# A change to a kernel

A Trainium2 kernel in raw Bass. Each change is traced through the code before it is run; then its result is given, and at the end why.

## The inputs

From the reference program:

~~~python
kernel_name = 'mk_sandwich_d2_jaxref_r8_4a3301'
~~~

The reference program's inputs, by name, type and shape:

~~~text
L0_attn_x: float32 [2, 1024, 128]
L0_attn_Wq: float32 [512, 128]
L0_attn_Wk: float32 [512, 128]
L0_attn_Wv: float32 [1024, 128]
L0_ffn_gate_w: float32 [8, 128]
L0_ffn_w1: float32 [8, 128, 128]
L0_ffn_b1: float32 [8, 128]
L0_ffn_w2: float32 [8, 128, 128]
L0_ffn_b2: float32 [8, 128]
L0_ffn_w3: float32 [8, 128, 128]
L0_ffn_b3: float32 [8, 128]
L0_ffn_sw1: float32 [256, 128]
L0_ffn_sw2: float32 [256, 128]
L0_ffn_sw3: float32 [128, 256]
L1_attn_Wq: float32 [128, 128]
L1_attn_bq: float32 [128]
L1_attn_Wk: float32 [128, 128]
L1_attn_bk: float32 [128]
L1_attn_Wv: float32 [128, 128]
L1_attn_bv: float32 [128]
L1_attn_Wo: float32 [128, 128]
L1_attn_bo: float32 [128]
L1_ffn_wqkv: float32 [2, 128, 1536]
L1_ffn_q_scale: float32 [2, 64]
L1_ffn_k_scale: float32 [2, 64]
L1_ffn_wo: float32 [2, 512, 128]
L1_ffn_ln_g: float32 [2, 128]
L1_ffn_ln_b: float32 [2, 128]
L1_ffn_w1: float32 [2, 128, 682]
L1_ffn_b1: float32 [2, 682]
L1_ffn_w2: float32 [2, 341, 128]
L1_ffn_b2: float32 [2, 128]
~~~

## The kernel

This version passes the check below. Parts that the changes do not touch are left out, as marked.

~~~python
from contextlib import ExitStack
import concourse.bass as bass
from concourse import mybir
F32 = mybir.dt.float32
BF16 = mybir.dt.bfloat16
U32 = mybir.dt.uint32
ALU = mybir.AluOpType
ACT = mybir.ActivationFunctionType
AX_X = mybir.AxisListType.X
P = 128
D = 128
BATCH, SEQ = 2, 1024
TOK = BATCH * SEQ
TILES = TOK // P
QT = SEQ // P
CH = 512
NCH = TOK // CH
# ... lines 18 to 20 left out
PAIRS = H0 // 2
E0, HE, I0 = 8, 128, 256
H1, HD1 = 16, 8
GROUPS = H1 // 4
STRIP = 32
DEPTH, H2, HD2, WIN = 2, 8, 64, 64
INNER = H2 * HD2
QK = 8.0
HID = int(D * 4 * 2 / 3)
ARENA = 15360
NPB = 4
class Chain:
    def __init__(self, eng, sem, base=0):
        self.eng, self.sem, self.base, self.n = eng, sem, base, 0
# ... lines 35 to 39 left out
    def step(self, ins):
        self.link(ins)
        self.settle()
def build(nc, a, out, UNTIL=4):
    with ExitStack() as ctx:
        def sb(name, shape, dt=F32):
            return ctx.enter_context(nc.sbuf_tensor(name, shape, dt))
        def sem(name):
            return ctx.enter_context(nc.semaphore(name))
        x_sb = sb("x_sb", [P, TILES, D])
        xn = sb("xn", [P, TILES, D])
        xT = sb("xT", [P, TOK])
        yT = sb("yT", [P, TOK])
        ident = sb("ident", [P, P])
# ... lines 54 to 58 left out
        ps = ctx.enter_context(nc.psum_tensor("ps", [P, 8, CH], F32))
        q_st = sb("q_st", [P, SEQ])
        k_st = sb("k_st", [P, SEQ])
        v_st = sb("v_st", [P, QT, 256])
        probs = sb("probs", [P, NPB, SEQ])
        probsT = sb("probsT", [P, 2, QT, CH])
        negmax = sb("negmax", [P, 2 * STRIP])
        rowsum = sb("rowsum", [P, 2 * STRIP])
        rrow = sb("rrow", [P, 2 * STRIP])
# ... lines 68 to 75 stand in the diff
        def carve(at, *shape):
            n = 1
            for x in shape:
                n *= x
            v = arena[:, at:at + n]
            if len(shape) > 1:
                names = "abcd"[:len(shape)]
                v = v.rearrange(f"p ({' '.join(names)}) -> p {' '.join(names)}",
                                **{c: x for c, x in zip(names[1:], shape[1:])})
            return v, at + n
        fnat, at = carve(0, 30, P)
        gnat = sb("gnat", [STRIP, P])
        fT, at = carve(at, E0 + 1, 3, P)
        swT, at = carve(at, 6, P)
# ... lines 90 to 92 left out
        sel_f, at = carve(at, E0, 2, P)
        sel_f = sel_f[0:STRIP]
        sel, at = carve(at, (E0 + 1) * P)
# ... lines 96 to 101 left out
        e_sel = work2[0:STRIP, 2304:2560].bitcast(BF16).rearrange("p (s n c) -> p s n c", s=2, n=2)
        ws = probsT[:, :, :, :].rearrange("p a k c -> p (a k) c")
        e_xs, e_mask, e_h, e_t3, e_t = (ws[:, 2 * i:2 * i + 2, :] for i in range(5))
        e_sg, e_sh = ws[:, 10:12, :], ws[:, 12:14, :]
        gw = probs[:, 0, :].rearrange("p (n t e) -> p n t e", t=TILES, e=E0)
# ... lines 107 to 127 stand in the diff
        M1 = [(0, P), (P, P), (2 * P, HID - 2 * P)]
        SUB = P // WIN
        w4qkv = work2[:, :].rearrange("p (l n) -> p l n", l=DEPTH)
        w4o = w0v[:, 0:4, :].rearrange("p s c -> p (s c)").rearrange("p (l n c) -> p l n c", l=DEPTH, c=P)
        b4 = sb("b4", [P, DEPTH, 9])
# ... lines 133 to 135 left out
        rot_c, at = carve(0, TILES, 2, HD2)
        rot_s, at = carve(at, TILES, 2, HD2)
        base_c, at = carve(at, QT, 2, HD2)
        base_s, at = carve(at, QT, 2, HD2)
        mask_f, at = carve(at, 2, P)
        hT, at = carve(at, WIN + TOK)
        l_qkv, at = carve(at, 3 * INNER)
        l_o, at = carve(at, 4, P)
        l_up, at = carve(at, 2 * HID)
        l_down, at = carve(at, 3, P)
        w4up, at = carve(at, DEPTH, 2 * HID)
        w4down, at = carve(at, DEPTH, 3, P)
        qk_scale, at = carve(at, DEPTH, 2, HD2)
        hq, at = carve(at, 2, P)
        hv, at = carve(at, 2, P + WIN)
# ... lines 151 to 174 left out
        s_ld_c = sem("s_ld_c")
        s_ld_z = sem("s_ld_z")
# ... lines 177 to 182 left out
        s_xT = sem("s_xT")
# ... lines 184 to 230 left out
        s_e_x3 = sem("s_e_x3")
        s_e_h = sem("s_e_h")
        s_e_t3 = sem("s_e_t3")
# ... lines 234 to 248 stand in the diff
        s_c_negmax = sem("s_c_negmax")
        s_c_exp = sem("s_c_exp")
        s_c_transA = sem("s_c_transA")
        s_c_transB = sem("s_c_transB")
        s_c_evA = sem("s_c_evA")
        s_c_evB = sem("s_c_evB")
        s_c_pv = sem("s_c_pv")
        s_c_o = sem("s_c_o")
        s_c_rr = sem("s_c_rr")
        s_c_rrp = sem("s_c_rrp")
        s_c_rT = sem("s_c_rT")
        s_c_bc = sem("s_c_bc")
        s_c_oT = sem("s_c_oT")
        s_c_bp = sem("s_c_bp")
        s_c_by = sem("s_c_by")
# ... lines 264 to 306 left out
        s_f_a = sem("s_f_a")
        s_f_ge = sem("s_f_ge")
        s_f_u = sem("s_f_u")
# ... lines 310 to 315 stand in the diff
            for b in range(BATCH):
                sp.dma_start(x_sb[:, b * QT:(b + 1) * QT, :],
                             a["L0_attn_x"][b].rearrange("(t p) d -> p t d", p=P)).then_inc(s_ld_x, 16)
            sp.dma_start(ident[:, :], a["c_ident"]).then_inc(s_ld_w0, 16)
            sp.dma_start(wnat[:, 0:4, :], a["L0_attn_Wq"].rearrange("(n p) d -> p n d", p=P)).then_inc(s_ld_w0, 16)
            sp.dma_start(wnat[:, 4:8, :], a["L0_attn_Wk"].rearrange("(n p) d -> p n d", p=P)).then_inc(s_ld_w0, 16)
            sp.dma_start(wnat[:, 8:16, :], a["L0_attn_Wv"].rearrange("(n p) d -> p n d", p=P)).then_inc(s_ld_w0, 16)
            for i, w in enumerate(("L0_ffn_w1", "L0_ffn_w2", "L0_ffn_w3")):
                sp.dma_start(fnat[:, 8 * i:8 * i + 8, :], a[w].rearrange("e h d -> h e d")).then_inc(s_ld_f, 16)
            sp.dma_start(fnat[:, 24:26, :], a["L0_ffn_sw1"].rearrange("(n p) d -> p n d", p=P)).then_inc(s_ld_f, 16)
            sp.dma_start(fnat[:, 26:28, :], a["L0_ffn_sw2"].rearrange("(n p) d -> p n d", p=P)).then_inc(s_ld_f, 16)
            sp.dma_start(fnat[:, 28:30, :], a["L0_ffn_sw3"].rearrange("d (n i) -> d n i", n=2)).then_inc(s_ld_f, 16)
            for i, w in enumerate(("L0_ffn_gate_w", "L0_ffn_b1", "L0_ffn_b2", "L0_ffn_b3")):
# ... lines 329 to 336 stand in the diff
            sp.dma_start(b3o[:, :], a["L1_attn_bo"].rearrange("(d o) -> d o", o=1)).then_inc(s_ld_c, 16)
            sp.wait_ge(s_ld_z, 1)
            for j in range(4):
# ... lines 340 to 352 stand in the diff
            sp.dma_start(mask_f, a["c_mask"]).then_inc(s_ld_r, 16)
            sp.dma_start(w4up[:, :, :], a["L1_ffn_w1"].rearrange("l d n -> d l n")).then_inc(s_ld_d, 16)
            for l in range(DEPTH):
                for m, (r, n) in enumerate(M1):
                    sp.dma_start(w4down[0:n, l, m, :], a["L1_ffn_w2"][l, r:r + n, :]).then_inc(s_ld_d, 16)
                    for part in range(2):
                        sp.dma_start(b4[0:n, l, 3 * part + m:3 * part + m + 1],
                                     a["L1_ffn_b1"][l, HID * part + r:HID * part + r + n]
                                     .rearrange("(d o) -> d o", o=1)).then_inc(s_ld_d, 16)
                for m, w in enumerate(("L1_ffn_b2", "L1_ffn_ln_g", "L1_ffn_ln_b")):
                    sp.dma_start(b4[:, l, 6 + m:7 + m], a[w][l].rearrange("(d o) -> d o", o=1)).then_inc(s_ld_d, 16)
                for m, w in enumerate(("L1_ffn_q_scale", "L1_ffn_k_scale")):
                    sp.dma_start(qk_scale[:, l, m, :], a[w][l].partition_broadcast(P)).then_inc(s_ld_d, 16)
            sp.wait_ge(s_res, UNTIL)
            for b in range(BATCH):
                sp.dma_start(out[b].rearrange("(t p) d -> p t d", p=P),
                             x_sb[:, b * QT:(b + 1) * QT, :]).then_inc(s_out, 16)
            sp.wait_ge(s_out, 16 * BATCH)
# ... lines 371 to 382 left out
        def _(pe):
# ... lines 384 to 423 left out
            def a_proj_v(b, m):
                pe.wait_ge(s_a_q, m)
                for half, done in ((0, s_a_projv0), (1, s_a_projv1)):
                    if half:
                        pe.wait_ge(s_a_k, m)
                    for i in range(4):
                        kt = 4 * half + i
# ... lines 431 to 439 left out
            with pe.Fori(0, PAIRS) as p:
                for b in range(BATCH):
                    n0 = 2 * NU * p + NU * b
                    m = 2 * p + b
                    def scores(u):
                        r, qt = R0 * (u // QT), u % QT
                        if u == 0:
                            pe.wait_ge(s_a_q, m + 1)
                            pe.wait_ge(s_a_k, m + 1)
                            pe.wait_ge(s_a_v0, m + 1)
                        elif u == 1:
                            pe.wait_ge(s_a_v1, m + 1)
                        else:
                            pe.wait_ge(s_a_exp, n0 + u - 1)
                        for n in range(2):
                            ins = pe.matmul(ps[:, 2 * (u % 2) + n, :], q_st[r:r + R0, qt * P:(qt + 1) * P],
                                            k_st[r:r + R0, n * CH:(n + 1) * CH], start=True, stop=True)
                        ins.then_inc(s_a_scores, 1)
# ... lines 458 to 572 left out
                    if k >= 1:
                        down(k - 1)
                down(2 * NCH - 1)
# ... lines 576 to 629 stand in the diff
                        pe.wait_ge(s_c_evA, n0 + u + 1)
                        for kt in range(min(4, qt + 1)):
                            ins = pe.transpose(ps[:, 4, kt * P:(kt + 1) * P],
# ... lines 633 to 692 stand in the diff
            with pe.Fori(0, DEPTH) as l:
                T0 = TILES * l
                def proj_qk(t, par):
# ... lines 696 to 704 left out
                def step(t, par):
# ... lines 706 to 817 left out
        def _(dve):
            ch = Chain(dve, s_dve)
# ... lines 820 to 835 left out
            def norm_out(k):
# ... lines 837 to 841 left out
                for t in range(TILES):
                    ch.link(dve.tensor_scalar(xn[:, t, :], ps[:, t // 4, (t % 4) * P:(t % 4 + 1) * P],
                                              mv[:, t, 0:1], rstd[:, t:t + 1], ALU.subtract, ALU.mult))
# ... lines 845 to 854 stand in the diff
            dve.sem_inc(s_a_oadd, 1)
            dve.wait_ge(s_ld_x, 16 * BATCH)
            norm_in(0)
            for g, dst in enumerate((w0q[:, 0:4, :], w0k[:, 0:4, :], w0v[:, 0:2, :], w0v[:, 2:4, :])):
                dve.wait_ge(s_w0p, g + 1)
                ch.link(dve.tensor_copy(dst, ps[:, 4 + g, :].rearrange("p (n c) -> p n c", n=dst.shape[1])))
            ch.settle()
# ... lines 862 to 884 left out
            dve.memset(yT[:, :], 0.0).then_inc(s_a_ozero, 1)
            def a_evac_k(m):
                dve.wait_ge(s_a_projk, m)
                dve.tensor_copy(k_st[:, :].rearrange("p (n c) -> p n c", n=2), ps[:, 2:4, :]).then_inc(s_a_k, 1)
# ... lines 889 to 895 left out
            with dve.Fori(0, PAIRS) as p:
                for b in range(BATCH):
# ... lines 898 to 904 left out
                    def rrecip(u):
                        dve.wait_ge(s_a_exp, n0 + u + 1)
                        dve.reciprocal(rrow[:, u:u + 1], rowsum[:, u:u + 1]).then_inc(s_a_rrow, 1)
# ... lines 908 to 966 left out
            dve.sem_inc(s_G, 1)
# ... lines 968 to 977 left out
            with dve.Fori(0, E0 // 2) as i:
# ... lines 979 to 987 left out
                for k in range(2 * NCH):
# ... lines 989 to 999 left out
                    dve.scalar_tensor_tensor(out=e_t[:, k % 2, :], in0=ps[:, 7, :], scalar=e_b[:, s, 1:2],
                                             in1=e_t3[:, k % 2, :], op0=ALU.add, op1=ALU.mult)\
# ... lines 1002 to 1004 left out
                    if k == NCH + 1:
                        e_weights(0, 2 * i + 2, s_e_wA)
            norm_out(1)
# ... lines 1008 to 1031 stand in the diff
                        dve.wait_ge(s_c_scores, n0 + u + 1)
                        if u >= 2:
                            dve.wait_ge(s_c_exp, n0 + u - 1)
                        dve.sem_inc(s_c_go, 1)
                        s2 = ps[:, 2 * (u % 2):2 * (u % 2) + 2, :].rearrange("p n c -> p (n c)")[:, 0:w]
                        dve.tensor_tensor_reduce(c_sb[:, u % 2, 0:w], s2, c_T[:, j, SEQ - w:SEQ], 1.0, -3.0e38,
                                                 ALU.add, ALU.max, cmax[:, u:u + 1]).then_inc(s_c_bias, 1)
                        dve.wait_ge(s_c_bias, n0 + u + 1)
                        dve.tensor_scalar(negmax[:, u:u + 1], cmax[:, u:u + 1], -1.0, None, ALU.mult)\
                           .then_inc(s_c_negmax, 1)
                    def copy_out(u):
                        j, qt = u % 4, u // 4
                        if qt >= 4:
                            dve.wait_ge(s_c_transB, h0 + u - CU // 2 + 1)
                            dve.tensor_copy(c_pT[:, qt % 2, j, 4:qt + 1, :],
                                            ps[:, 5, 0:(qt - 3) * P].rearrange("p (k c) -> p k c", c=P))\
                               .then_inc(s_c_evB, 1)
                    for u in range(CU):
# ... lines 1050 to 1063 stand in the diff
            ch.link(dve.tensor_copy(ident_b[:, :], ident[:, :]))
            ch.link(dve.memset(hT[:, :], 0.0))
            ch.link(dve.memset(d_kT[:, :, :, :], 0.0))
            dve.wait_ge(s_ld_r, 16 * 3)
            ch.link(dve.tensor_copy(mask_b, mask_f[:, 1:2, :].to_broadcast([P, TILES, P])))
            ch.settle()
# ... lines 1070 to 1073 left out
            dve.wait_ge(s_xT, NCH * 4)
            dve.sem_inc(s_d_init, 1)
            PER_LAYER = 42
            with dve.Fori(0, DEPTH) as l:
# ... lines 1078 to 1102 left out
                dve.sem_inc(s_d_wst, 1)
# ... lines 1104 to 1130 left out
                def step(t, par):
                    n = T0 + t
                    if exists(t, 2):
                        rotate(t + 2, par)
                    if exists(t, -1):
                        dve.wait_ge(s_d_pt, n)
                        dve.tensor_copy(d_pT[:, :, :].rearrange("p h c -> p (h c)"),
                                        ps[:, 4:6, :].rearrange("p n c -> p (n c)")).then_inc(s_d_pT, 1)
                    if exists(t, 0):
                        dve.wait_ge(s_d_s, n + 1)
                        dve.tensor_reduce(d_nm[:, par, :], ps[:, 6:8, :].rearrange("p n (h c) -> p (n h) c", c=P),
                                          AX_X, ALU.max).then_inc(s_d_nm, 1)
                        dve.wait_ge(s_d_nm, n + 1)
                        dve.tensor_scalar(d_nm8[:, par, :], d_nm[:, par, :], -QK, None, ALU.mult)\
                           .then_inc(s_d_nm8, 1)
                    if exists(t, -2):
                        dve.wait_ge(s_d_w, n - 1)
                        z = xT[:, bass.ds((t - 2) * P, P)]
                        dve.tensor_tensor(z, ps[:, 3, 0:P], z, ALU.add).then_inc(s_d_z, 1)
                    if exists(t, 3):
                        copy_hq(t + 3, 1 - par)
                    if exists(t, 1):
                        copy_hv(t + 1, 1 - par)
                    if exists(t, 0):
                        dve.wait_ge(s_d_e, n + 1)
                        dve.reciprocal(d_rr[:, par, :], d_sum[:, par, :]).then_inc(s_d_rr, 1)
# ... lines 1157 to 1202 left out
        def _(act):
# ... lines 1204 to 1223 left out
            with act.Fori(0, PAIRS) as p:
                for b in range(BATCH):
                    n0 = 2 * NU * p + NU * b
                    m = 2 * p + b
                    def soft(u):
                        act.wait_ge(s_a_negmax, n0 + u + 1)
                        if u >= NPB:
                            act.wait_ge(s_a_trans, 2 * (n0 + u - NPB) + 2)
                        s2 = ps[:, 2 * (u % 2):2 * (u % 2) + 2, :].rearrange("p n c -> p (n c)")
                        act.activation(probs[:, u % NPB, :], s2, ACT.Exp, bias=negmax[:, u:u + 1],
                                       accum_out=rowsum[:, u:u + 1]).then_inc(s_a_exp, 1)
# ... lines 1235 to 1250 left out
            act.activation(gw[:, 1], gw[:, 0], ACT.Exp).then_inc(s_gexp, 1)
            for k in range(2 * NCH):
# ... lines 1253 to 1258 left out
                if k >= 3 and k % 2 == 1:
                    c = k // 2 - 1
                    act.wait_ge(s_sh_z, c + 1)
                    act.copy(yT[:, c * CH:(c + 1) * CH], ps[:, 4 + c % 2, :]).then_inc(s_sh_y, 1)
            act.wait_ge(s_sh_z, NCH)
            act.copy(yT[:, (NCH - 1) * CH:NCH * CH], ps[:, 4 + (NCH - 1) % 2, :]).then_inc(s_sh_y, 1)
            for g in range(NCH):
                act.wait_ge(s_gTp, g + 1)
                act.copy(gT[:, g * CH:(g + 1) * CH], ps[0:STRIP, 6 + g % 2, :]).then_inc(s_gT, 1)
            with act.Fori(0, E0 // 2) as i:
                n0 = 2 * NCH * i
                def mask(k):
# ... lines 1271 to 1273 left out
                    act.copy(e_mask[:, k % 2, :], ps[:, 2, :]).then_inc(s_e_mask, 1)
                mask(0)
                for k in range(2 * NCH):
# ... lines 1277 to 1279 left out
                    act.activation(e_h[:, k % 2, :], ps[:, 3 + k % 2, :], ACT.Silu,
                                   bias=e_b[:, k // NCH, 0:1]).then_inc(s_e_h, 1)
            norm_out(1)
# ... lines 1283 to 1299 stand in the diff
                    m = 2 * g + b
                    h0 = CU // 2 * m
                    def soft(u):
                        qt = u // 4
                        w = (qt + 1) * P
                        act.wait_ge(s_c_negmax, n0 + u + 1)
                        if u >= NPB:
                            v = u - NPB
                            if v // 4 >= 4:
# ... lines 1309 to 1316 stand in the diff
                        act.wait_ge(s_c_transA, n0 + u + 1)
# ... lines 1318 to 1340 stand in the diff
                               bias=bias_y[:, 0:1]).then_inc(s_c_yc, 1)
            act.wait_ge(s_c_yc, NCH)
            act.sem_inc(s_y[2], 1)
            norm_out(2)
            norm_in(3)
            with act.Fori(0, DEPTH) as l:
# ... lines 1347 to 1351 left out
                def step(t, par):
                    n = T0 + t
                    if exists(t, 0):
                        act.wait_ge(s_d_qkt, n + 1)
                        act.copy(d_qT, ps[:, 4, :].rearrange("p (m c) -> p m c", m=4)).then_inc(s_d_qT, 1)
                        act.copy(d_kT[:, par, :, :], ps[:, 5, :].rearrange("p (m c) -> p m c", m=4))\
                           .then_inc(s_d_kT, 1)
                    if exists(t, 2):
                        square(t + 2, par)
                    if exists(t, 0):
                        act.wait_ge(s_d_vp, n + 1)
                        act.copy(d_va[:, par, :], ps[:, 2, :])
                        act.copy(d_vs[:, par, :], ps[:, 3, :]).then_inc(s_d_v, 1)
                        act.wait_ge(s_d_nm8, n + 1)
                        for h in range(H2):
                            ins = act.activation(d_p[:, par, h, :], ps[:, 6 + h // 4, (h % 4) * P:(h % 4 + 1) * P],
                                                 ACT.Exp, bias=d_nm8[:, par, h:h + 1], scale=QK,
                                                 accum_out=d_sum[:, par, h:h + 1])
                        ins.then_inc(s_d_e, 1)
                    if exists(t, -1):
                        act.wait_ge(s_d_o, n)
                        act.copy(d_o[:, 1 - par, :, :], ps[:, 2, :].rearrange("p (m c) -> p m c", m=4))\
                           .then_inc(s_d_oT, 1)
# ... lines 1375 to 1378 left out
                act.activation(sd[:, :], mv[:, :, 1], ACT.Sqrt, bias=eps_c[:, 0:1]).then_inc(s_f_sd, 1)
                for g in range(NCH):
                    act.wait_ge(s_f_xp, NCH * l + g + 1)
                    act.activation(yT[:, g * CH:(g + 1) * CH], ps[:, 4 + g, :], ACT.Identity,
                                   bias=l_b[:, 8:9], scale=l_b[:, 7:8]).then_inc(s_f_yT, 1)
                for c in range(NCH):
                    for m, (r, n) in enumerate(M1):
# ... lines 1386 to 1389 left out
                        act.activation(gbuf[0:n, c % 2, m, :], ps[0:n, m, :], ACT.Gelu,
                                       bias=l_b[0:n, 3 + m:4 + m]).then_inc(s_f_ge, 1)
            norm_out(3)
        @block.gpsimd
        def _(pool):
# ... lines 1395 to 1405 left out
            pool.sem_inc(s_e_y, 2)
            pool.wait_ge(s_sh_y, NCH)
            with pool.Fori(0, E0 // 2) as i:
                for k in range(2 * NCH):
                    c = k % NCH
                    y = yT[:, c * CH:(c + 1) * CH]
                    pool.wait_ge(s_e_t, 2 * NCH * i + k + 1)
                    pool.wait_ge(s_e_y, 2 * NCH * i + k + 2)
# ... lines 1414 to 1433 stand in the diff
                def unit_norm(t, par):
                    n = T0 + t
                    kq = d_kq[par]
                    pool.wait_ge(s_d_m, n + 1)
                    pool.tensor_tensor(kq, d_mA[:, par, :], d_mB[:, par, :], ALU.add).then_inc(s_d_add, 1)
# ... lines 1439 to 1445 left out
                def step(t, par):
                    if exists(t, 2):
                        unit_norm(t + 2, par)
                    if exists(t, 0):
                        v = d_p[:, par, :, :]
                        pool.wait_ge(s_d_rr, T0 + t + 1)
                        pool.tensor_tensor(v, v, d_rr[:, par, :].unsqueeze(2).to_broadcast([P, H2, P]), ALU.mult)\
                            .then_inc(s_d_p, 1)
# ... lines 1454 to 1456 left out
def _constants():
    import numpy as np
    f = np.float32
    c = {"c_ident": np.eye(128, dtype=f)}
    e, part, r = np.meshgrid(np.arange(E0), np.arange(2), np.arange(STRIP), indexing="ij")
    pick = np.where(part == 0, (r < 24) & (r % 8 == e), r == 24 + e).astype(f)
    c["c_sel"] = np.ascontiguousarray(np.broadcast_to(pick.transpose(2, 0, 1)[..., None], (STRIP, E0, 2, P)))
    c["c_iota8"] = np.ascontiguousarray(np.broadcast_to(np.arange(E0, dtype=f), (P, TILES, E0)))
# ... lines 1465 to 1471 stand in the diff
    pos = np.arange(SEQ, dtype=f)
    angle = pos[:, None] * (f(1.0) / np.power(f(10000.0), half / f(HD2)))[None, :]
    base = (half + f(0.4 * HD2)) / f(1.4 * HD2)
    scale = np.power(base[None, :], ((pos - SEQ // 2) / f(WIN // 2))[:, None])
    cos, sin = np.cos(angle), np.sin(angle)
    both = lambda u, v: np.concatenate([u, v], axis=1)
# ... lines 1478 to 1484 left out
_INS = [
# ... lines 1486 to 1496 left out
    "L0_ffn_b1",
    "L0_ffn_b2",
    "L0_ffn_b3",
# ... lines 1500 to 1510 stand in the diff
    "L1_ffn_w2",
    "L1_ffn_b1",
    "L1_ffn_b2",
# ... lines 1514 to 1532 left out
~~~

## The check

Each version is built for the chip and then run in the instruction-level simulator with its race detector on. The run must end, and the outputs must be finite and agree with the reference within bounds. A version can fail by a data race, a semaphore race, a deadlock, NaN or inf, wrong values, a read of memory that it has not written, or a refusal by the build. The simulator fills memory that was never written with NaN and refuses most reads of bytes that still belong to an earlier tile. The race detector takes semaphore waits and drains, with what follows from them, as order. Queue order serves between TensorE's matmuls and transposes, except in the row-tile case below; on another engine it does not order a compute instruction's write after an earlier compute instruction's read, whatever the distance. It also counts as data races, when nothing orders them, two engines on one PSUM bank and 32-partition quadrant, reads included; two matmuls from different row tiles of one tiling mode into one bank and quadrant; and two Pool instructions in which different Q7 cores both read or both write the same 16 partitions, the cores being counted from each operand's start partition. A wait on an engine's compute instruction covers its earlier compute instructions. Most reads of SBUF or PSUM bytes last written under another tensor's name are refused, padding included.

## Change 1, to the kernel above

~~~diff
--- before.py
+++ after.py
@@ -68,8 +68,8 @@
         wq_st = sb("wq_st", [P, P])
         wk_st = sb("wk_st", [P, P])
         wv_st = sb("wv_st", [P, 256])
-        w0q = sb("w0q", [P, PAIRS + 1, P])
-        w0k = sb("w0k", [P, PAIRS + 1, P])
+        w0qk = sb("w0qk", [P, 2, PAIRS + 1, P])
+        w0q, w0k = w0qk[:, 0, :, :], w0qk[:, 1, :, :]
         w0v = sb("w0v", [P, PAIRS + 1, 256])
         wnat = probsT[:, 0, :, :].rearrange("p k (n c) -> p (k n) c", c=P)[:, 0:16, :]
         arena = sb("arena", [P, ARENA])
@@ -107,21 +107,27 @@
         gmax = sb("gmax", [P, TILES])
         gsum = sb("gsum", [P, TILES])
         top_i = sb("top_i", [P, TILES, E0], U32)
-        nat3 = sb("nat3", [P, 3, P])
-        w3 = sb("w3", [P, GROUPS + 1, 3, P])
+        nat3 = sb("nat3", [P, 4, P])
+        b3n = sb("b3n", [P, 3])
         w3o = sb("w3o", [P, GROUPS, P])
-        b3 = sb("b3", [P, GROUPS + 1, 3])
         b3o = sb("b3o", [P, 1])
-        c_w = sb("c_w", [P, 3, P])
-        c_b = sb("c_b", [P, 3])
         bias_y = sb("bias_y", [P, 1])
-        slopes = sb("slopes", [P, H1])
+        slopes = sb("slopes", [P, H1 + 4])
         rel = sb("rel", [P, SEQ])
         sel_q = sb("sel_q", [STRIP, QT, P])
+        v_nat = sb("v_nat", [P, TILES, P])
+        scr = nc.dram_tensor("c_parts", (2, 3, BATCH, P, SEQ), BF16, kind="Internal").ap()
+        c_qs = [q_st[:, :].bitcast(BF16).rearrange("p (c n) -> p c n", c=2),
+                yT[:, 0:SEQ].bitcast(BF16).rearrange("p (c n) -> p c n", c=2)]
+        c_ks = [k_st[:, :].bitcast(BF16).rearrange("p (c n) -> p c n", c=2),
+                yT[:, SEQ:TOK].bitcast(BF16).rearrange("p (c n) -> p c n", c=2)]
+        c_v = v_st[:, :, :].rearrange("p a b -> p (a b)").rearrange("p (b k c) -> p b k c", b=2, k=QT)
         c_sb, at = carve(0, 2, SEQ)
         c_T, at = carve(at, 4, SEQ)
-        oT, at = carve(at, GROUPS, TOK)
-        c_o, at = carve(at, 1, SEQ)
+        c_part = arena[:, at:at + 6 * SEQ].bitcast(BF16).rearrange("p (w b n c) -> p w b n c", w=2, b=2, n=3)
+        oT0, at = carve(at, GROUPS, SEQ)
+        oT1, at = carve(at, GROUPS + 1, SEQ)
+        c_o = w0qk[:, :, :, :].rearrange("p a b c -> p (a b c)")[:, 0:SEQ]
         c_rT = sb("c_rT", [STRIP, P])
         cmax = sb("cmax", [P, STRIP])
         c_pT = probsT[:, :, :, :].rearrange("p a k c -> p a (k c)").rearrange("p a (j k q) -> p a j k q", j=4, k=QT)
@@ -234,15 +240,19 @@
         s_e_x2 = sem("s_e_x2")
         s_e_t = sem("s_e_t")
         s_e_y = sem("s_e_y")
-        s_c_wst = sem("s_c_wst")
-        s_c_pad = sem("s_c_pad")
         s_c_go = sem("s_c_go")
-        s_c_projq = sem("s_c_projq")
-        s_c_projk = sem("s_c_projk")
+        s_c_proj = sem("s_c_proj")
+        s_c_qe = sem("s_c_qe")
+        s_c_ke = sem("s_c_ke")
+        s_c_kr = sem("s_c_kr")
+        s_c_pq = sem("s_c_pq")
+        s_c_pk = sem("s_c_pk")
+        s_c_scr = sem("s_c_scr")
+        s_c_st = [sem(f"s_c_st{b}") for b in range(BATCH)]
         s_c_projv = sem("s_c_projv")
-        s_c_q = sem("s_c_q")
-        s_c_k = sem("s_c_k")
         s_c_v = sem("s_c_v")
+        s_c_vz = sem("s_c_vz")
+        s_c_vst = sem("s_c_vst")
         s_c_T = sem("s_c_T")
         s_c_scores = sem("s_c_scores")
         s_c_bias = sem("s_c_bias")
@@ -310,6 +320,8 @@
         s_f_y = sem("s_f_y")
         s_f_z = sem("s_f_z")
         s_d_init = sem("s_d_init")
+        STACK = 16 * 24
+        CU = 4 * QT
         block = ctx.enter_context(nc.Block())
         @block.sync
         def _(sp):
@@ -329,8 +341,10 @@
                 sp.dma_start(gnat[8 * i:8 * i + 8, :], a[w]).then_inc(s_ld_f, 16)
             sp.dma_start(sel_f[:, :, :, :], a["c_sel"]).then_inc(s_ld_f, 16)
             sp.dma_start(iota8[:, :, :], a["c_iota8"]).then_inc(s_ld_f, 16)
-            for i, w in enumerate(("L1_attn_Wq", "L1_attn_Wk", "L1_attn_Wv")):
+            for i, w in enumerate(("L1_attn_Wq", "L1_attn_Wk", "L1_attn_Wv", "L1_attn_Wo")):
                 sp.dma_start(nat3[:, i, :], a[w]).then_inc(s_ld_c, 16)
+            for i, w in enumerate(("L1_attn_bq", "L1_attn_bk", "L1_attn_bv")):
+                sp.dma_start(b3n[:, i:i + 1], a[w].rearrange("(d o) -> d o", o=1)).then_inc(s_ld_c, 16)
             sp.dma_start(slopes[:, :], a["c_slopes"]).then_inc(s_ld_c, 16)
             sp.dma_start(rel[:, :], a["c_rel"]).then_inc(s_ld_c, 16)
             sp.dma_start(sel_q[:, :, :], a["c_selq"]).then_inc(s_ld_c, 16)
@@ -340,13 +354,32 @@
                 r = STRIP * j
                 sp.dma_start(w3o[r:r + HD1, :, :],
                              a["L1_attn_Wo"].rearrange("(g j e) o -> j e g o", j=4, e=HD1)[j]).then_inc(s_ld_c, 16)
-                for i, w in enumerate(("L1_attn_bq", "L1_attn_bk", "L1_attn_bv")):
-                    sp.dma_start(b3[r:r + HD1, 0:GROUPS, i],
-                                 a[w].rearrange("(g j e) -> j e g", j=4, e=HD1)[j],
-                                 allow_slow_non_contiguous=True).then_inc(s_ld_c, 16)
             sp.wait_ge(s_y[1], 1)
             sp.dma_start(w4qkv[:, :, :], a["L1_ffn_wqkv"].rearrange("l d n -> d l n")).then_inc(s_ld_d, 16)
             sp.dma_start(w4o, a["L1_ffn_wo"].rearrange("l (n p) d -> p l n d", p=P)).then_inc(s_ld_d, 16)
+            def c_stack(g, b):
+                for j in range(4):
+                    head = bass.ds((4 * g + j) * HD1, HD1)
+                    for part, times in enumerate((3, 3, 2)):
+                        r = 64 * (j % 2) + 24 * part
+                        sp.dma_start(c_qs[b][r:r + HD1 * times, j // 2, :],
+                                     scr[0, part, b, head, :].unsqueeze(0).to_broadcast([times, HD1, SEQ]))\
+                          .then_inc(s_c_st[b], 16)
+                        sp.dma_start(c_ks[b][r:r + HD1 * times, j // 2, :], scr[1, 0:times, b, head, :])\
+                          .then_inc(s_c_st[b], 16)
+            for b in range(BATCH):
+                for w, whole in ((0, s_c_pq), (1, s_c_pk)):
+                    sp.wait_ge(whole, b + 1)
+                    sp.dma_start(scr[w, :, b, :, :].rearrange("n p c -> p n c"), c_part[:, w, b, :, :])\
+                      .then_inc(s_c_scr, 16)
+                sp.wait_ge(s_c_scr, 32 * (b + 1))
+                c_stack(0, b)
+            with sp.Fori(0, GROUPS - 1) as g:
+                for b in range(BATCH):
+                    sp.wait_ge(s_c_scores, 8 * QT * g + 4 * QT * (b + 1))
+                    sp.sem_inc(s_c_go, 1)
+                    c_stack(g + 1, b)
+            sp.sem_inc(s_c_st[0], STACK)
             sp.wait_ge(s_y[2], 1)
             sp.dma_start(base_c, a["c_rotc"].rearrange("(t p) n d -> p t n d", p=P)).then_inc(s_ld_r, 16)
             sp.dma_start(base_s, a["c_rots"].rearrange("(t p) n d -> p t n d", p=P)).then_inc(s_ld_r, 16)
@@ -576,54 +609,57 @@
             pe.wait_ge(s_y[1], 1)
             norm_out(1)
             norm_in(2)
-            def c_proj_q(b):
-                for n in range(2):
-                    ins = pe.matmul(ps[:, n, :], c_w[:, 0, :], xT[:, b * SEQ + n * CH:b * SEQ + (n + 1) * CH],
+            pe.wait_ge(s_xT, NCH * 3)
+            pe.wait_ge(s_ld_c, 16 * 15)
+            pe.matmul(ps[:, 4, 0:1], nat3[:, 3, :], b3n[:, 2:3], start=True, stop=True).then_inc(s_c_bp, 1)
+            for b in range(BATCH):
+                if b == 1:
+                    pe.wait_ge(s_c_by, 1)
+                for w in range(2):
+                    for n in range(2):
+                        ins = pe.matmul(ps[:, 4 * b + 2 * w + n, :], nat3[:, w, :],
+                                        xT[:, b * SEQ + n * CH:b * SEQ + (n + 1) * CH], start=True, stop=True)
+                    ins.then_inc(s_c_proj, 1)
+            pe.wait_ge(s_c_qe, 1)
+            pe.wait_ge(s_c_ke, 1)
+            for t in range(TILES):
+                ins = pe.matmul(ps[:, t // 4, (t % 4) * P:(t % 4 + 1) * P], xT[:, t * P:(t + 1) * P],
+                                nat3[:, 2, :], start=True, stop=True)
+            ins.then_inc(s_c_projv, 1)
+            pe.wait_ge(s_c_qe, 2)
+            pe.wait_ge(s_c_ke, 4)
+            pe.wait_ge(s_c_v, 1)
+            def c_scores(b, u):
+                r, c, qt = 64 * (u % 2), u % 4 // 2, u // 4
+                w = (qt + 1) * P
+                for n in range((w + CH - 1) // CH):
+                    e = min(w, (n + 1) * CH)
+                    ins = pe.matmul(ps[:, 2 * (u % 2) + n, 0:e - n * CH],
+                                    c_qs[b][r:r + 64, c, qt * P:(qt + 1) * P],
+                                    c_ks[b][r:r + 64, c, n * CH:e], start=True, stop=True)
+                ins.then_inc(s_c_scores, 1)
+            def c_turn_sums(f, b, h0):
+                pe.wait_ge(s_c_rr, f + 1)
+                pe.wait_ge(s_c_evB, h0 + 1)
+                pe.transpose(ps[0:STRIP, 5, 0:P], rrow[:, CU * (1 - b):CU * (2 - b)], ident[:, :])\
+                  .then_inc(s_c_rrp, 1)
+            def c_spread(f, half):
+                if half == 0:
+                    pe.wait_ge(s_c_rT, f + 1)
+                else:
+                    pe.wait_ge(s_c_oT, 2 * f + 1)
+                for i in range(4):
+                    ins = pe.matmul(ps[:, 5, i * P:(i + 1) * P], sel_q[:, 4 * half + i, :], c_rT[:, :],
                                     start=True, stop=True)
-                ins.then_inc(s_c_projq, 1)
-            def c_proj_k(b):
-                for n in range(2):
-                    ins = pe.matmul(ps[:, 2 + n, :], c_w[:, 1, :], xT[:, b * SEQ + n * CH:b * SEQ + (n + 1) * CH],
-                                    start=True, stop=True)
-                ins.then_inc(s_c_projk, 1)
-            def c_proj_v(b, m):
-                pe.wait_ge(s_c_q, m)
-                for kt in range(QT):
-                    t = b * QT + kt
-                    ins = pe.matmul(ps[:, kt // 4, (kt % 4) * P:(kt % 4 + 1) * P], xT[:, t * P:(t + 1) * P],
-                                    c_w[:, 2, :], start=True, stop=True)
-                ins.then_inc(s_c_projv, 1)
-            pe.wait_ge(s_xT, NCH * 3)
-            pe.wait_ge(s_c_wst, 1)
-            pe.wait_ge(s_ld_c, 16 * 23)
-            for g in range(GROUPS):
-                ins = pe.matmul(ps[:, 4, 0:1], w3o[:, g, :], b3[:, g, 2:3], start=(g == 0), stop=(g == GROUPS - 1))
-            ins.then_inc(s_c_bp, 1)
-            c_proj_q(0)
-            c_proj_k(0)
-            c_proj_v(0, 1)
-            pe.wait_ge(s_c_by, 1)
-            CU = 4 * QT
+                ins.then_inc(s_c_bc, 1)
+            pe.wait_ge(s_c_st[0], STACK)
+            c_scores(0, 0)
+            c_scores(0, 1)
             with pe.Fori(0, GROUPS) as g:
                 for b in range(BATCH):
                     n0 = 2 * CU * g + CU * b
                     m = 2 * g + b
                     h0 = CU // 2 * m
-                    def scores(u):
-                        r, qt = STRIP * (u % 4), u // 4
-                        if u == 0:
-                            pe.wait_ge(s_c_q, m + 1)
-                            pe.wait_ge(s_c_v, m + 1)
-                            pe.wait_ge(s_c_k, m + 1)
-                        if u >= 2:
-                            pe.wait_ge(s_c_bias, n0 + u - 1)
-                        w = (qt + 1) * P
-                        for n in range((w + CH - 1) // CH):
-                            e = min(w, (n + 1) * CH)
-                            ins = pe.matmul(ps[:, 2 * (u % 2) + n, 0:e - n * CH],
-                                            q_st[r:r + STRIP, qt * P:(qt + 1) * P],
-                                            k_st[r:r + STRIP, n * CH:e], start=True, stop=True)
-                        ins.then_inc(s_c_scores, 1)
                     def turn(u):
                         qt = u // 4
                         pe.wait_ge(s_c_exp, n0 + u + 1)
@@ -633,60 +669,63 @@
                                                probs[:, u % NPB, kt * P:(kt + 1) * P], ident[:, :])
                         ins.then_inc(s_c_transA, 1)
                         if qt >= 4:
+                            if u == CU // 2:
+                                pe.wait_ge(s_c_oT, 2 * m + 2)
                             pe.wait_ge(s_c_evB, h0 + u - CU // 2 + 1)
                             for kt in range(4, qt + 1):
                                 ins = pe.transpose(ps[:, 5, (kt - 4) * P:(kt - 3) * P],
                                                    probs[:, u % NPB, kt * P:(kt + 1) * P], ident[:, :])
                             ins.then_inc(s_c_transB, 1)
                     def weigh(qt):
+                        if qt == 0:
+                            pe.wait_ge(s_c_vst, m + 1)
                         pe.wait_ge(s_c_evA, n0 + 4 * qt + 5)
                         if qt >= 4:
                             pe.wait_ge(s_c_evB, h0 + 4 * (qt - 4) + 5)
                         pe.wait_ge(s_c_o, QT * m + qt + 1)
-                        if qt < 2:
-                            pe.wait_ge(s_c_oT, m + 1)
                         for kt in range(qt + 1):
                             for j in range(4):
                                 ins = pe.matmul(ps[STRIP * j:STRIP * j + STRIP, 6 + qt % 2, 0:P],
-                                                v_st[:, kt, STRIP * j:STRIP * j + STRIP],
+                                                c_v[:, b, kt, STRIP * j:STRIP * j + STRIP],
                                                 c_pT[:, qt % 2, j, kt, :], start=(kt == 0), stop=(kt == qt),
                                                 tile_position=(0, STRIP * j))
                         ins.then_inc(s_c_pv, 1)
                     for u in range(CU):
-                        scores(u)
+                        if u >= 2:
+                            pe.wait_ge(s_c_bias, n0 + u - 1)
+                            c_scores(b, u)
                         if u >= 3:
                             turn(u - 3)
+                        if u == 2:
+                            c_turn_sums(m, b, h0)
+                        if u == 4:
+                            c_spread(m, 0)
+                        if u == 6:
+                            c_spread(m, 1)
                         if u >= 7 and u % 4 == 3:
                             weigh((u - 7) // 4)
-                    if b == 1:
-                        pe.wait_ge(s_c_wst, g + 2)
+                    pe.wait_ge(s_c_st[1 - b], STACK * (g + 1 + b))
                     pe.wait_ge(s_c_bias, n0 + CU - 1)
-                    c_proj_q(1 - b)
+                    c_scores(1 - b, 0)
                     turn(CU - 3)
                     turn(CU - 2)
                     pe.wait_ge(s_c_bias, n0 + CU)
-                    c_proj_k(1 - b)
+                    c_scores(1 - b, 1)
                     turn(CU - 1)
                     weigh(QT - 1)
-                    pe.wait_ge(s_c_rr, m + 1)
-                    pe.wait_ge(s_c_evA, n0 + CU + 1)
-                    pe.transpose(ps[0:STRIP, 4, 0:P], rrow[:, 0:CU], ident[:, :]).then_inc(s_c_rrp, 1)
-                    c_proj_v(1 - b, m + 2)
-                    pe.wait_ge(s_c_rT, m + 1)
-                    pe.wait_ge(s_c_o, QT * (m + 1) + 2)
-                    for qt in range(QT):
-                        ins = pe.matmul(ps[:, 6 + qt // 4, (qt % 4) * P:(qt % 4 + 1) * P], sel_q[:, qt, :],
-                                        c_rT[:, :], start=True, stop=True)
-                    ins.then_inc(s_c_bc, 1)
-            pe.wait_ge(s_c_oT, 2 * GROUPS + 1)
+            m = 2 * GROUPS
+            c_turn_sums(m, 0, CU // 2 * m)
+            c_spread(m, 0)
+            c_spread(m, 1)
+            pe.wait_ge(s_c_oT, 4 * GROUPS + 2)
+            pe.wait_ge(s_c_o, QT * m + 2)
             for c in range(NCH):
                 for g in range(GROUPS):
-                    ins = pe.matmul(ps[:, 4 + c, :], w3o[:, g, :], oT[:, g, c * CH:(c + 1) * CH],
+                    o = (oT0[:, g, :], oT1[:, g + 1, :])[c // 2]
+                    ins = pe.matmul(ps[:, 4 + c, :], w3o[:, g, :], o[:, (c % 2) * CH:(c % 2 + 1) * CH],
                                     start=(g == 0), stop=(g == GROUPS - 1))
                 ins.then_inc(s_c_y, 1)
             pe.wait_ge(s_c_yc, NCH)
-            pe.wait_ge(s_c_v, 2 * GROUPS + 1)
-            pe.wait_ge(s_c_k, 2 * GROUPS + 1)
             norm_out(2)
             norm_in(3)
             pe.wait_ge(s_d_init, 1)
@@ -845,10 +884,8 @@
                 ch.settle()
                 dve.tensor_tensor(x_sb[:, :, :], x_sb[:, :, :], xn[:, :, :], ALU.add).then_inc(s_res, 1)
                 dve.wait_ge(s_res, k + 1)
-            dve.memset(w3[:, :, :, :], 0.0)
             dve.memset(w3o[:, :, :], 0.0)
-            dve.memset(b4[:, :, :], 0.0)
-            dve.memset(b3[:, :, :], 0.0).then_inc(s_ld_z, 1)
+            dve.memset(b4[:, :, :], 0.0).then_inc(s_ld_z, 1)
             dve.sem_inc(s_c_evB, 1)
             dve.memset(eps_c[:, :], EPS).then_inc(s_eps, 1)
             dve.sem_inc(s_a_evB, 1)
@@ -1008,24 +1045,40 @@
             norm_in(2)
             dve.wait_ge(s_c_bp, 1)
             dve.tensor_tensor(bias_y[:, :], ps[:, 4, 0:1], b3o[:, :], ALU.add).then_inc(s_c_by, 1)
-            def c_evac_q(m):
-                dve.wait_ge(s_c_projq, m)
-                dve.tensor_scalar(q_st[:, :].rearrange("p (n c) -> p n c", n=2), ps[:, 0:2, :], c_b[:, 0:1],
-                                  HD1 ** -0.5, ALU.add, ALU.mult).then_inc(s_c_q, 1)
-            c_evac_q(1)
-            CU = 4 * QT
-            dve.sem_inc(s_c_T, 1)
+            def c_tables(g):
+                for j in range(4):
+                    ins = dve.tensor_scalar(c_T[:, j, :], rel[:, :], slopes[:, bass.ds(4 * g + j, 1)], None, ALU.mult)
+                ins.then_inc(s_c_T, 1)
+            def c_recip(b):
+                dve.reciprocal(rrow[:, CU * (1 - b):CU * (2 - b)], rowsum[:, CU * (1 - b):CU * (2 - b)])\
+                   .then_inc(s_c_rr, 1)
+            def c_divide(f, b, g, half):
+                n = slice(half * CH, (half + 1) * CH)
+                o = oT0[:, g, n] if b else oT1[:, g, n]
+                dve.wait_ge(s_c_o, QT * f + 2)
+                dve.wait_ge(s_c_bc, 2 * f + half + 1)
+                dve.tensor_tensor(o, ps[:, 5, :], c_o[:, n], ALU.mult).then_inc(s_c_oT, 1)
+            for b in range(BATCH):
+                q = probs[:, 2 * b, :]
+                dve.wait_ge(s_c_proj, 2 * b + 1)
+                dve.tensor_scalar(q.rearrange("p (n c) -> p n c", n=2), ps[:, 4 * b:4 * b + 2, :], b3n[:, 0:1],
+                                  HD1 ** -0.5, ALU.add, ALU.mult).then_inc(s_c_qe, 1)
+                dve.wait_ge(s_c_qe, b + 1)
+                ch.step(dve.tensor_copy(c_part[:, 0, b, 0, :], q))
+                ch.step(dve.tensor_tensor(q, q, c_part[:, 0, b, 0, :], ALU.subtract))
+                ch.step(dve.tensor_copy(c_part[:, 0, b, 1, :], q))
+                dve.tensor_tensor(c_part[:, 0, b, 2, :], q, c_part[:, 0, b, 1, :], ALU.subtract).then_inc(s_c_pq, 1)
+                if b == 0:
+                    c_tables(0)
+            dve.memset(c_o, 0.0)
+            ch.step(dve.memset(rowsum[:, :], 1.0))
             with dve.Fori(0, GROUPS) as g:
                 for b in range(BATCH):
                     n0 = 2 * CU * g + CU * b
                     m = 2 * g + b
                     h0 = CU // 2 * m
                     if b == 0:
-                        for j in range(4):
-                            ins = dve.tensor_scalar(c_T[:, j, :], rel[:, :], slopes[:, bass.ds(4 * g + j, 1)], None,
-                                                    ALU.mult)
-                        ins.then_inc(s_c_T, 1)
-                        dve.wait_ge(s_c_T, g + 2)
+                        dve.wait_ge(s_c_T, g + 1)
                     def bias(u):
                         j, qt = u % 4, u // 4
                         w = (qt + 1) * P
@@ -1050,14 +1103,21 @@
                         bias(u)
                         if u >= 3:
                             copy_out(u - 3)
-                    c_evac_q(m + 2)
+                        if u == 1:
+                            dve.wait_ge(s_c_exp, n0 + 1)
+                            c_recip(b)
+                        if u == 5:
+                            c_divide(m, b, g, 0)
+                        if u == 7:
+                            c_divide(m, b, g, 1)
                     for u in range(CU - 3, CU):
                         copy_out(u)
-                    dve.wait_ge(s_c_exp, n0 + CU)
-                    dve.reciprocal(rrow[:, 0:CU], rowsum[:, 0:CU]).then_inc(s_c_rr, 1)
-                    dve.wait_ge(s_c_bc, m + 1)
-                    dve.tensor_tensor(oT[:, g, b * SEQ:(b + 1) * SEQ], ps[:, 6:8, :].rearrange("p n c -> p (n c)"),
-                                      c_o[:, 0, :], ALU.mult).then_inc(s_c_oT, 1)
+                    if b == 1:
+                        c_tables(g + 1)
+            dve.wait_ge(s_c_exp, 2 * GROUPS * CU)
+            c_recip(0)
+            c_divide(2 * GROUPS, 0, GROUPS, 0)
+            c_divide(2 * GROUPS, 0, GROUPS, 1)
             norm_out(2)
             norm_in(3)
             ch.link(dve.memset(half_c[:, :], -0.5))
@@ -1283,17 +1343,26 @@
             norm_in(2)
             act.sem_inc(s_c_evA, 1)
             act.sem_inc(s_c_o, 2)
-            def c_evac_k(m):
-                act.wait_ge(s_c_projk, m)
-                act.activation(k_st[:, :].rearrange("p (n c) -> p n c", n=2), ps[:, 2:4, :], ACT.Identity,
-                               bias=c_b[:, 1:2]).then_inc(s_c_k, 1)
-            def c_evac_v(m):
-                act.wait_ge(s_c_projv, m)
-                act.copy(v_st[:, :, 0:P].rearrange("p (n k) c -> p n k c", n=2),
-                         ps[:, 0:2, :].rearrange("p n (k c) -> p n k c", k=4)).then_inc(s_c_v, 1)
-            c_evac_k(1)
-            c_evac_v(1)
-            CU = 4 * QT
+            def c_key(b, part):
+                k = probs[:, 2 * b + 1, :]
+                if part == 0:
+                    act.wait_ge(s_c_proj, 2 * b + 2)
+                    act.activation(k.rearrange("p (n c) -> p n c", n=2), ps[:, 4 * b + 2:4 * b + 4, :], ACT.Identity,
+                                   bias=b3n[:, 1:2]).then_inc(s_c_ke, 1)
+                    act.wait_ge(s_c_ke, 3 * b + 1)
+                else:
+                    act.wait_ge(s_c_kr, 2 * b + 1)
+                act.copy(c_part[:, 1, b, part, :], k).then_inc(s_c_ke, 1)
+            def c_keep_sums(f):
+                act.wait_ge(s_c_rrp, f + 1)
+                act.copy(c_rT[:, :], ps[0:STRIP, 5, 0:P]).then_inc(s_c_rT, 1)
+            c_key(0, 0)
+            c_key(0, 1)
+            c_key(1, 0)
+            act.wait_ge(s_c_projv, 1)
+            act.copy(v_nat[:, :, :].rearrange("p (n k) c -> p n (k c)", n=4), ps[:, 0:4, :]).then_inc(s_c_v, 1)
+            c_key(1, 1)
+            act.wait_ge(s_c_kr, 4)
             with act.Fori(0, GROUPS) as g:
                 for b in range(BATCH):
                     n0 = 2 * CU * g + CU * b
@@ -1309,8 +1378,8 @@
                                 act.wait_ge(s_c_transB, h0 + v - CU // 2 + 1)
                             else:
                                 act.wait_ge(s_c_transA, n0 + v + 1)
-                        act.activation(probs[:, u % NPB, 0:w], c_sb[:, u % 2, 0:w], ACT.Exp,
-                                       bias=negmax[:, u:u + 1], accum_out=rowsum[:, u:u + 1]).then_inc(s_c_exp, 1)
+                        act.activation(probs[:, u % NPB, 0:w], c_sb[:, u % 2, 0:w], ACT.Exp, bias=negmax[:, u:u + 1],
+                                       accum_out=rowsum[:, CU * b + u:CU * b + u + 1]).then_inc(s_c_exp, 1)
                     def copy_out(u):
                         j, qt = u % 4, u // 4
                         k = min(4, qt + 1)
@@ -1318,23 +1387,24 @@
                         act.copy(c_pT[:, qt % 2, j, 0:k, :],
                                  ps[:, 4, 0:k * P].rearrange("p (k c) -> p k c", c=P)).then_inc(s_c_evA, 1)
                     def out_tile(qt):
+                        if qt == 0:
+                            act.wait_ge(s_c_oT, 2 * m + 2)
                         act.wait_ge(s_c_pv, QT * m + qt + 1)
-                        act.copy(c_o[:, 0, qt * P:(qt + 1) * P], ps[:, 6 + qt % 2, 0:P]).then_inc(s_c_o, 1)
+                        act.copy(c_o[:, qt * P:(qt + 1) * P], ps[:, 6 + qt % 2, 0:P]).then_inc(s_c_o, 1)
                     for u in range(CU):
                         if u >= 3:
                             copy_out(u - 3)
                         if u >= 8 and u % 4 == 0:
                             out_tile((u - 8) // 4)
                         soft(u)
+                        if u == 3:
+                            c_keep_sums(m)
                     copy_out(CU - 3)
                     copy_out(CU - 2)
-                    c_evac_k(m + 2)
                     copy_out(CU - 1)
                     out_tile(QT - 2)
                     out_tile(QT - 1)
-                    act.wait_ge(s_c_rrp, m + 1)
-                    act.copy(c_rT[:, :], ps[0:STRIP, 4, 0:P]).then_inc(s_c_rT, 1)
-                    c_evac_v(m + 2)
+            c_keep_sums(2 * GROUPS)
             for c in range(NCH):
                 act.wait_ge(s_c_y, c + 1)
                 act.activation(yT[:, c * CH:(c + 1) * CH], ps[:, 4 + c, :], ACT.Identity,
@@ -1414,20 +1484,28 @@
                     pool.tensor_tensor(y, y, e_t[:, k % 2, :], ALU.add).then_inc(s_e_y, 1)
             pool.wait_ge(s_e_y, E0 * NCH + 2)
             pool.sem_inc(s_y[1], 1)
-            pool.sem_inc(s_c_oT, 1)
-            pool.wait_ge(s_ld_c, 16 * 23)
-            for i in range(3):
-                ins = pool.tensor_copy(w3[:, 0:GROUPS, i, :].rearrange("p g (j e) -> p g j e", e=STRIP)[:, :, :, 0:HD1],
-                                       nat3[:, i, :].rearrange("p (g j e) -> p g j e", j=4, e=HD1))
-            ins.then_inc(s_c_pad, 1)
-            pool.wait_ge(s_c_pad, 1)
-            def c_weights(g):
-                pool.tensor_copy(c_w[:, :, :], w3[:, g, :, :])
-                pool.tensor_copy(c_b[:, :], b3[:, g, :]).then_inc(s_c_wst, 1)
-            c_weights(0)
-            with pool.Fori(0, GROUPS) as g:
-                pool.wait_ge(s_c_scores, 8 * QT * g + 4 * QT + 1)
-                c_weights(g + 1)
+            pool.memset(v_st[:, :, :], 0.0).then_inc(s_c_vz, 1)
+            for b in range(BATCH):
+                k = probs[:, 2 * b + 1, :]
+                pool.wait_ge(s_c_ke, 3 * b + 2)
+                pool.tensor_tensor(k, k, c_part[:, 1, b, 0, :], ALU.subtract).then_inc(s_c_kr, 1)
+                pool.wait_ge(s_c_ke, 3 * b + 3)
+                pool.wait_ge(s_c_kr, 2 * b + 1)
+                pool.tensor_tensor(c_part[:, 1, b, 2, :], k, c_part[:, 1, b, 1, :], ALU.subtract).then_inc(s_c_kr, 1)
+                pool.wait_ge(s_c_kr, 2 * b + 2)
+                pool.sem_inc(s_c_pk, 1)
+            def c_values(g, b):
+                pool.tensor_copy(c_v[:, b, :, :].rearrange("p k (j e) -> p k j e", j=4)[:, :, :, 0:HD1],
+                                 v_nat[:, b * QT:(b + 1) * QT, bass.ds(4 * HD1 * g, 4 * HD1)]
+                                 .rearrange("p k (j e) -> p k j e", j=4)).then_inc(s_c_vst, 1)
+            pool.wait_ge(s_c_v, 1)
+            pool.wait_ge(s_c_vz, 1)
+            c_values(0, 0)
+            c_values(0, 1)
+            with pool.Fori(0, GROUPS - 1) as g:
+                for b in range(BATCH):
+                    pool.wait_ge(s_c_pv, 2 * QT * g + QT * (b + 1))
+                    c_values(g + 1, b)
             pool.wait_ge(s_d_init, 1)
             with pool.Fori(0, DEPTH) as l:
                 T0 = TILES * l
@@ -1465,7 +1543,7 @@
     p, k = np.arange(P)[:, None], np.arange(SEQ)[None, :] - (SEQ - P)
     c["c_rel"] = np.where(k <= p, k - p, -1e32).astype(f)
     c["c_slopes"] = np.ascontiguousarray(np.broadcast_to(
-        np.power(f(2.0 ** (-8.0 / H1)), np.arange(1, H1 + 1, dtype=f)), (P, H1))).astype(f)
+        np.power(f(2.0 ** (-8.0 / H1)), np.arange(1, H1 + 5, dtype=f)), (P, H1 + 4))).astype(f)
     r, q, s = np.meshgrid(np.arange(STRIP), np.arange(QT), np.arange(P), indexing="ij")
     c["c_selq"] = ((r // 4 == q) & (r % 4 == s // STRIP)).astype(f)
     half = np.arange(0, HD2, 2, dtype=f)
@@ -1500,11 +1578,11 @@
     "L1_attn_Wq",
     "L1_attn_Wk",
     "L1_attn_Wv",
-    "L1_attn_bo",
     "L1_attn_Wo",
     "L1_attn_bq",
     "L1_attn_bk",
     "L1_attn_bv",
+    "L1_attn_bo",
     "L1_ffn_wqkv",
     "L1_ffn_wo",
     "L1_ffn_w1",
~~~

### Trace

1. Hunks in order.
- `w0qk` merges `w0q` and `w0k`; both stay as views.
- `nat3` grows to 4 slots. `b3n`, `v_nat` and DRAM `scr` are new. `c_qs`/`c_ks` are bf16 views of `q_st`, `k_st` and `yT`; `c_v` views `v_st`; `c_part`, `oT0` and `oT1` are in the arena; `c_o` is in `w0qk`.
- Semaphores: `s_c_proj/qe/ke/kr/pq/pk/scr/st/vz/vst` added, old ones removed. `STACK = 384`, `CU = 32`.
- SP: new loads, `c_stack`, the split parts to `scr`, a loop of `GROUPS - 1`, and a closing `sem_inc`.
- PE: all projections first, scores with 64 rows, sums of turn m-1 handled inside turn m.
- DVE: split of q, tables per group, deferred reciprocal and divide.
- ACT: `c_key`, `v_nat`, `c_keep_sums`. Pool: split of k, `c_values`.
- Constants: `c_slopes` has 20 columns; `_INS` is reordered.

2. Load count. `s_ld_c`: 4 weights, 3 biases, slopes, rel and selq (3), b3o (1), 4 pieces of Wo: 15. PE waits `16 * 15`. `c_tables(g + 1)` reaches g=4 and reads slopes columns 16..19, which exist. Closed.

3. Arena layout in fp32 columns. `c_sb` 0..2048, `c_T` 2048..6144. `c_part` is `arena[:, 6144:12288]`, 12288 bf16 elements = 2*2*3*1024. `oT0` is 6144..10240, `oT1` 10240..15360 = ARENA. It fits, but `c_part` lies under all of `oT0` and the first two rows of `oT1`.
Relative to 6144, per [w, b] block (1536 columns): [0,0] 0..1536, [0,1] 1536..3072, [1,0] 3072..4608, [1,1] 4608..6144. Row 0 of `oT1` is 4096..5120.

4. Projection banks. b=0 uses banks 0..3, b=1 banks 4..7 after `s_c_by`. The v products reuse 0..3 after `s_c_qe` 1 and `s_c_ke` 1. The first scores wait `s_c_qe` 2, `s_c_ke` 4 and `s_c_v` 1. ACT counts: key(0,0) gives 1, 2; key(0,1) gives 3; key(1,0) gives 4, 5; key(1,1) gives 6. The read of banks 6..7 is number 4, so it is covered. Closed.

5. k split. Pool waits `s_c_ke` 2, subtracts, kr=1. ACT waits kr 1 for part 1, ke=3. Pool waits 3 and kr 1, writes part 2, kr=2, then `s_c_pk`. For b=1: 5, 3, 6, 4. The SP reads follow `s_c_pk`, and every part is behind it. For q, `s_c_pq` is on the last DVE write, and a wait covers the earlier ones. Closed.

6. Stack contents. Rows per head: 24 + 24 + 16 = 64, so no unwritten row is read by `c_scores`. q part 0 meets k parts 0..2, part 1 meets 0..2, part 2 meets 0..1. Score row base is 64*(u%2) and banks are 2*(u%2)+n, so each bank keeps one row tile. Closed.

7. First turn, m=0. DVE at u=1 takes reciprocals of `rowsum[:, 32:64]`, memset to 1.0. PE transposes at u=2 after `s_c_rr` 1 and `s_c_evB` 1 (given by `dve.sem_inc(s_c_evB, 1)`). ACT copies to `c_rT`, PE spreads at u=4 and u=6 into bank 5, with the second spread after `s_c_oT` 1. DVE divides at u=5 and u=7, reading `c_o`, which was memset. Values are finite zeros and row 0 of `oT1` is a dummy. The bank hand-over closes, but those dummy writes do touch memory.

8. Do the dummy writes hit `c_part` while it is still needed? With b=0, g=0, `o = oT1[:, 0, n]`.
- Half 0 writes relative 4096..4608, inside [1,0], part 2. Its reader is SP's `c_part[:, 1, 0]` DMA. SP waits `s_c_scr` 32, then issues `c_stack(0, 0)`; PE waits `pe.wait_ge(s_c_st[0], STACK)`; DVE waits scores. Ordered.
- Half 1 writes relative 4608..5120, which is [1,1] part 0. Its DMA reader is `sp.dma_start(scr[w, :, b, ...], c_part[:, w, b, :, :])` with w=1, b=1. SP issues that after `c_stack(0, 0)`. Its completion is seen only by `sp.wait_ge(s_c_scr, 64)`, then by `c_stack(0, 1)` on `s_c_st[1]`.

9. Who waits for `s_c_st[1]` before DVE's u=7 in m=0? DVE waits in that stretch are `s_c_T`, `s_c_scores`, `s_c_exp`, `s_c_bias`, `s_c_transB`, `s_c_o` 2 and `s_c_bc` 2. `s_c_o` 2 comes from ACT's initial `sem_inc`. PE up to its spread at u=6 waits `s_c_st[0]`, `s_c_bias`, `s_c_exp`, `s_c_evA`, `s_c_evB`, `s_c_rr`, `s_c_rT` and `s_c_oT`. ACT waits on Pool through `s_c_kr` 4, which orders the writers of k parts, not the DMA reader. PE's first wait on `s_c_st[1]` is `pe.wait_ge(s_c_st[1 - b], STACK * (g + 1 + b))` after the whole u loop. So nothing orders the DMA's read of [1,1] part 0 before DVE's write. The Trainium skill's DMA page makes the full completion semaphore the ordering a kernel author has; here it reaches neither PE nor DVE in time. This is an unordered SBUF read and write.

10. `oT0` row 0 is first written in m=1, after PE took `s_c_st[1]` 384, which follows `s_c_scr` 64. That part closes; only the dummy half is exposed.

11. `s_c_st[0]` counts. Required: 384, then 768, 1152, 1536, 1920 at the ends of the b=1 turns. Four stacks give 1536 and `sp.sem_inc(s_c_st[0], STACK)` gives the last 384. SP's last loop trip (g=2, b=1) waits scores 64*2 + 64 = 192. PE has issued 2 + 5*32 + 30 = 192 scores after u=31 of m=5, before its wait for 1536. SP may therefore issue `c_stack(3, 1)` and run the `sem_inc` while `c_stack(3, 0)` is in flight; the value 1536 can be reached by different increments. This is a semaphore race, but in turn 5.

12. Remaining: `c_values(g + 1, b)` waits `s_c_pv` 64... with QT=8, 16g + 8(b+1), the turn's last weigh. `weigh` takes `s_c_vst` m+1: Pool's first two steps give 2, and later ones follow `s_c_pv`. The final sums use turn 8, with `s_c_oT` up to 18 = 4*4 + 2. These close without a deadlock.

13. Ranking. The overlap of `oT1[:, 0, 512:1024]` with `c_part[:, 1, 1, 0, :]` is met in the first turn and lacks order on every schedule, though in time the DMA probably finishes early. The detector counts semaphore order, not elapsed time. The semaphore race of step 11 comes five turns later. The forecast is a data race.

Verdict before the run: it fails with a data race (chance of passing: 4 in 100).

### Result

The version failed with a data race.

~~~text
RaceCondition: Single-core race (core 0)
WRITE(arena) without proper synchronization with prior op READ(arena) that updates s_c_scr to 64, but this WRITE only waited on s_c_scr >= 32. The prior op is SDMA packets on HWDGE queue of SP (qSPDynamicHW) engines 0,1,2,3,4,5,6,7,8,9,10,11,12,13,14,15 (#62 on engine 0).
Prior Instruction I-121 :  SP DMACopy wait:S[s_c_pk]>=2 out=[dt.bfloat16@c_parts_set+917504:[[1024, 128], [262144, 3], [1, 1024]]] in=[dt.bfloat16@arena_set+21504:[[30720, 128], [1024, 3], [1, 1024]]] queue=qSPDynamicHW mode=Copy oob_is_err=True cce_op=AluOpType.bypass single_packet=False ant_dge_precooked=True  update:S[s_c_scr]+=16
Current Instruction I-4857 : DVE TensorTensor out=[dt.float32@arena_set:R[DVE_tmp_4862][[15360, 128], [1, 512]]] in=[dt.float32@ps_set+2560:[[4096, 128], [1, 512]], dt.float32@w0qk_set+512:[[1280, 128], [1, 512]]] op=AluOpType.mult  update:S[s_c_oT]++1
~~~

## Trying a fix

Step 9 found this fault: I-121 is the SP read of `c_part[:, 1, 1]` that brings `s_c_scr` to 64, I-4857 the first turn's `c_divide` into `oT1`. DVE needs that count. Step 11's `sem_inc` on `s_c_st[0]` is mended too: it must follow all 1536 counted increments.

~~~diff
--- before.py
+++ after.py
@@ -380,4 +380,5 @@
                     sp.sem_inc(s_c_go, 1)
                     c_stack(g + 1, b)
+            sp.wait_ge(s_c_st[0], STACK * GROUPS)
             sp.sem_inc(s_c_st[0], STACK)
             sp.wait_ge(s_y[2], 1)
@@ -1073,4 +1074,5 @@
             dve.memset(c_o, 0.0)
             ch.step(dve.memset(rowsum[:, :], 1.0))
+            dve.wait_ge(s_c_scr, 32 * BATCH)
             with dve.Fori(0, GROUPS) as g:
                 for b in range(BATCH):
~~~

Four DMAs bring `s_c_scr` to exactly 64, so every read of `c_part` precedes the DVE loop. Their inputs need nothing from that loop, so no deadlock follows. Four stacks bring `s_c_st[0]` to 1536 before the closing increment. No count or space changes. The remaining risk is a later fault that the first race hid, in the turn hand-overs or in the values. Chance of passing: 77 in 100.

The patched version passed the check.

The run confirms that the patched version passes in the simulator; it was not run on a chip. The DVE wait cures the reported race. It comes earlier than needed: it could stand just before the first turn's second divide, so the overlap of that turn's start with the b = 1 transfers is given up. The SP wait was not tested alone. "it must follow all 1536 counted increments" is too strict: following PE's wait for 1536 would also do.

## Why change 1 failed

The deciding rule is the one on the Trainium skill's DMA page: only the full completion semaphore shows that a DMA is finished. On a chip the order is missing too, and a late DMA would send overwritten key parts; whether timing hides it is not run.

Before the change no DMA in the printed lines read the arena columns under `oT`, and each turn's divide wrote that turn's own result, with no dummy first write.

The trace in hindsight. The forecast was right. Steps 8 and 9 decided it, with the exact columns and the missing wait; the message confirms both.

Step 9 is false in listing "`s_c_transB`" among DVE's waits before u=7: `copy_out` waits on it only for `qt >= 4`, which starts at u=16.

Step 12 is false in "waits `s_c_pv` 64": the first wait is 8, as its own formula 16g + 8(b+1) gives.

Neither touches the finding. Step 11's semaphore race was reported by no run. By the code it holds: the closing `sem_inc` was ordered neither after PE's wait for 1536 nor after the increments which that wait counts. The patched version orders it after those increments.

To carry over. When a staging buffer for a DMA is laid under later results, compare the columns of every early write, dummy first-turn writes included, with each DMA's read, and find the wait that carries that DMA's full count to the writer.
